# A change to a kernel

A Trainium2 kernel in raw Bass. Each change is traced through the code before it is run; then its result is given, and at the end why.

## The inputs

From the reference program:

~~~python
kernel_name = 'mk_audio_tower_d4_tok_audfeat512_r4_7ce488'
~~~

The reference program's inputs, by name, type and shape:

~~~text
x: float32 [4, 750, 128]
L0_tok_weight: float32 [128, 384]
L0_tok_bias: float32 [128]
L0_attn_expand: float32 [128, 544]
L0_attn_project: float32 [256, 128]
L0_attn_position_bias_mult: float32 []
L0_ffn_gfc1_w: float32 [128, 128]
L0_ffn_gfc1_b: float32 [128]
L0_ffn_gfc2_w: float32 [8, 128]
L0_ffn_gfc2_b: float32 [8]
L0_ffn_W1: float32 [512, 128]
L0_ffn_b1: float32 [512]
L0_ffn_W2: float32 [128, 512]
L0_ffn_b2: float32 [128]
L0_ffn_ln_g: float32 [128]
L0_ffn_ln_b: float32 [128]
L0_ffn_tv_W1: float32 [8, 512, 128]
L0_ffn_tv_b1: float32 [8, 512]
L0_ffn_tv_W2: float32 [8, 128, 512]
L0_ffn_tv_b2: float32 [8, 128]
L0_ffn_tv_ln_g: float32 [8, 128]
L0_ffn_tv_ln_b: float32 [8, 128]
L1_attn_Wq: float32 [128, 128]
L1_attn_bq: float32 [128]
L1_attn_Wk: float32 [128, 128]
L1_attn_bk: float32 [128]
L1_attn_Wv: float32 [128, 128]
L1_attn_bv: float32 [128]
L1_attn_Wo: float32 [128, 128]
L1_attn_bo: float32 [128]
L1_ffn_gate_Wk: float32 [128, 128]
L1_ffn_gate_bk: float32 [128]
L1_ffn_expert_queries: float32 [8, 128]
L1_ffn_Wqkv: float32 [8, 384, 128]
L1_ffn_bqkv: float32 [8, 384]
L1_ffn_Wo: float32 [8, 128, 128]
L1_ffn_bo: float32 [8, 128]
L1_ffn_g1: float32 [8, 128]
L1_ffn_be1: float32 [8, 128]
L1_ffn_W1: float32 [8, 512, 128]
L1_ffn_bf1: float32 [8, 512]
L1_ffn_W2: float32 [8, 128, 512]
L1_ffn_bf2: float32 [8, 128]
L1_ffn_g2: float32 [8, 128]
L1_ffn_be2: float32 [8, 128]
L2_attn_Wq: float32 [128, 128]
L2_attn_Wk: float32 [128, 128]
L2_attn_Wv: float32 [128, 128]
L2_attn_W1: float32 [16, 256]
L2_attn_b1: float32 [16]
L2_attn_W2: float32 [1, 16]
L2_attn_b2: float32 [1]
L2_ffn_attn_w: float32 [128, 1]
L2_ffn_attn_b: float32 [1]
L2_ffn_gate_w: float32 [128, 8]
L2_ffn_gate_b: float32 [8]
L2_ffn_w1: float32 [8, 128, 512]
L2_ffn_b1: float32 [8, 512]
L2_ffn_w2: float32 [8, 512, 128]
L2_ffn_b2: float32 [8, 128]
L3_attn_Wq: float32 [1024, 128]
L3_attn_Wk: float32 [1024, 128]
L3_attn_Wv: float32 [1024, 128]
L3_attn_Wo: float32 [128, 1024]
L3_ffn_gate_w: float32 [128, 8]
L3_ffn_gate_b: float32 [8]
L3_ffn_w1: float32 [8, 128, 256]
L3_ffn_b1: float32 [8, 256]
L3_ffn_w2: float32 [8, 256, 128]
L3_ffn_b2: float32 [8, 128]
~~~

## The kernel

This version passes the check below. Parts that the changes do not touch are left out, as marked.

~~~python
from contextlib import ExitStack, contextmanager
from dataclasses import dataclass
import concourse.bass as bass
from concourse import mybir
F32 = mybir.dt.float32
BF16 = mybir.dt.bfloat16
ALU = mybir.AluOpType
ACT = mybir.ActivationFunctionType
X = mybir.AxisListType.X
XY = mybir.AxisListType.XY
B, T_IN, D = 4, 750, 128
CONTEXT = 3
T = T_IN - CONTEXT + 1
P = 128
NT = (T + P - 1) // P
TP = NT * P
H0 = 3 * P
HALVES = ((0, H0), (H0, T))
E = 8
# ... lines 20 to 22 left out
FT = F // P
F3 = 256
# ... lines 25 to 31 left out
WQ_BIAS, WQ_END = 384, 386
WR_O, WR_UP, WR_DOWN, WR_BIAS, WR_NORM, WR_END = 0, 128, 640, 1154, 1159, 1161
# ... lines 34 to 36 left out
W4_UP, W4_DOWN, W4_BIAS, W4_END = 0, 256, 512, 515
# ... lines 38 to 53 left out
    at, out = 0, {}
# ... lines 55 to 88 left out
        self.engine, self.per_turn, self.n, self.loops = engine, per_turn, {}, []
    def now(self, name):
        value = self.n.get(name, 0)
        for register, loop in self.loops:
            per = self.per_turn.get((self.engine, loop, name), 0)
            if per:
                value = register * per + value
        return value
    def take(self, name, count=1):
        self.n[name] = self.n.get(name, 0) + count
        return self.now(name)
    @contextmanager
    def loop(self, eng, name, turns, entered):
        before = dict(self.n)
# ... lines 103 to 168 left out
    half, rest = divmod(rest, HALF)
# ... lines 170 to 188 left out
    now, before, after, keys = e < RUN, e > 0, e + 1 < RUN, e + 2 < RUN
# ... lines 190 to 263 left out
TANH_SLOTS = 3
X_SLOT, Y_SLOT = 0, 1
def last_attention_entries():
    out = [("query", 0, None), ("value", 0, None)]
    for e in range(E):
        for u in (5, 3, 4, 0):
            out.append(("score", e, u))
        if e + 1 < E:
            out.append(("query", e + 1, None))
        out.append(("score", e, 1))
        if e + 1 < E:
            out.append(("value", e + 1, None))
        out.append(("score", e, 2))
# ... lines 277 to 285 left out
def slot_before(i):
    return max((j for j in range(i) if slot_of(LAST[j]) == slot_of(LAST[i])), default=None)
def last_attention_cost(i):
    tiles = [last_entry(i - lag)[2] for lag in (0, SPREAD_LAG, WEIGH_LAG)]
    fill, spread, weigh = (0 if u is None else u + 1 for u in tiles)
    more = {"query": 1.4, "value": 1.2}.get(last_entry(i)[0], 0.2)
# ... lines 292 to 297 stand in the diff
        steps += [(("add", u, q), 3.95) for u in range(NT) for q in range(4)]
        steps += [(("add", NT, q), cost) for q, cost in enumerate((3.0, 1.5, 1.5, 4.0))]
        steps += norm_steps("h", *([(("fuse", EARLY), 12.0)] if b == 0 else []))
        return steps + [(("pool", 0), 3.0), (("pool", 1), 4.0), (("pool", 2), 1.5),
                        (("gate", 0), 3.0), (("gate", 1), 3.5)]
    if part == 1:
        steps = []
        for e in range(E):
            steps += [(("up2", e, i), 1.35) for i in range(FT)] + [(("down2", e, i), 2.6) for i in range(2)]
        steps.append((("back2",), 3.0))
        return steps + norm_steps("h", *([(("fuse", LATE), 12.0)] if b == 0 else []))
    if part == 2:
        return [(("last", i), last_attention_cost(i)) for i in range(len(LAST) + WEIGH_LAG)]
    steps = norm_steps("h") + [(("logits",), 1.2)]
    for e in range(E + 1):
# ... lines 313 to 324 stand in the diff
    for b, part in parts:
        steps, done = tail_steps(b, part), 0.0
        whole = sum(cost for _, cost in steps)
        for step, cost in steps:
            out.append(((done + cost / 2) / whole, b, part, step))
            done += cost
    return [(b, part, step) for _, b, part, step in sorted(out, key=lambda entry: entry[0])]
# ... lines 332 to 338 left out
class TailLane:
# ... lines 340 to 343 left out
    xT: object
    QT: object
# ... lines 346 to 361 left out
    gates: object
# ... lines 363 to 365 left out
def audio_tower(nc, A, per_turn):
    with ExitStack() as ctx:
        def sb(name, shape, dt=F32):
            return ctx.enter_context(nc.sbuf_tensor(name, shape, dt))
        S = {name: ctx.enter_context(nc.semaphore(name)) for name in SEMAPHORES}
        ps = ctx.enter_context(nc.psum_tensor("ps", [P, 8, 512], F32))
# ... lines 372 to 379 left out
        xT = sb("xT", [P, TP + CONTEXT - 1])
# ... lines 381 to 387 left out
        QT = sb("QT", [P, 2, TP])
# ... lines 389 to 431 left out
        gates = sb("gates", [P, 8, B * NT])
# ... lines 433 to 469 left out
        fourth_w = shared[:, 0:E * W4_END].rearrange("p (e n) -> p e n", e=E)
# ... lines 471 to 478 left out
        ident, ones = C("ident"), C("ones")
# ... lines 480 to 483 left out
        def tile_of(ap, t):
            return ap[:, t * P:(t + 1) * P]
        def flat(ap):
            return ap[:, :, :].rearrange("p t d -> p (t d)")
# ... lines 488 to 500 left out
        def small(k):
            if k == 0:
                return dict(spread=spread[:, :], hqb=hqb[:, :], top=top[:, :], neg_top=neg_top[:, :],
                            total=total[:, :], rtotal=rtotal[:, :], gating=(lg, lg2, ex, pick, cand, m1[:, 0:NT]),
                            gates=gates[:, :, 0:NT], gcol=gcol[:, :])
            at = 5 * G
            return dict(spread=wr[:, 0:P], hqb=wr[:, P:P + TP // 8], top=wrow[:, at:at + 2],
# ... lines 508 to 510 left out
                        gates=gates[:, :, NT:2 * NT], gcol=wrow[:, at + 20:at + 20 + NT])
# ... lines 512 to 514 left out
        tails = (
# ... lines 516 to 518 left out
            TailLane(1, h=tokens(piece(k_room, 0)), hn=tokens(piece(k_room, 1)), xn=tokens(piece(k_room, 2)),
                     xT=piece(k_room, 3), QT=(piece(q_room, 1), piece(q_room, 2)),
# ... lines 521 to 525 left out
        def planes4(lane, e, f):
            return (flat(lane.V[0]), flat(lane.V[1]), lane.probs[0], lane.probs[1])[2 * (e % 2) + f]
        def slot_banks(entry):
            return (2, 3) if slot_of(entry) == Y_SLOT else (0, 2)
        def slot_ap(entry, keys):
            first, end = slot_banks(entry)
# ... lines 532 to 548 left out
        def _(sp):
# ... lines 550 to 568 left out
            def load_x(b):
                lane = lanes[b % LANES]
                sp.wait_ge(S["x_free"], n.take("x_free"))
                sp.dma_start(lane.xT[:, 0:T_IN], A["xT"][b, :, :]).then_inc(S[f"x_loaded{lane.k}"], 16)
            def spill(first):
                for b in range(first, first + LANES):
                    sp.wait_ge(S["h_ready"], n.take("h_ready"))
                    sp.dma_start(saved["h"][b, :, :], flat(lanes[b % LANES].h)).then_inc(S["h_spilled"], 16)
                    if b + LANES < B:
                        load_x(b + LANES)
                for b in range(first, first + LANES):
                    sp.wait_ge(S["front_done"], n.take("front_done"))
                    sp.dma_start(saved["xn"][b, :, :], flat(lanes[b % LANES].xn)).then_inc(S["front_spilled"], 16)
                    sp.dma_start(saved["xT"][b, :, :], lanes[b % LANES].xT_).then_inc(S["front_spilled"], 16)
# ... lines 583 to 585 left out
            def spill_merged(b):
                sp.wait_ge(S["merged"], n.take("merged"))
                sp.dma_start(saved["h"][b, :, :], flat(h)).then_inc(S["merged_spilled"], 16)
                sp.wait_ge(S["merged_spilled"], n.take("merged_spilled", 16))
            def load_hn(b):
                sp.dma_start(flat(tails[b % 2].hn), saved["h"][b, :, :]).then_inc(S[f"hn_loaded_{b % 2}"], 16)
# ... lines 592 to 599 left out
            def experts():
                for e in range(-1, RUN + 1):
# ... lines 602 to 605 left out
                    for what, *at in expert_steps(e):
                        n.take("ring_done", ENTRIES.get(what, 0))
                        if what == "values" and at[1] == 1:
# ... lines 609 to 614 left out
                            if first_of_stage(x + 1):
                                sp.dma_start(xT_, saved["xT"][batch_of(x + 1), :, :]).then_inc(S["xt_loaded"], 16)
                            if first_of_stage(e - 1):
                                spill_merged(batch_of(e - 2))
                                sp.dma_start(flat(h), saved["h"][batch_of(e - 1), :, :]).then_inc(S["h_loaded"], 16)
# ... lines 620 to 626 left out
                        elif what == "merge" and at[1] == 0 and e < RUN:
                            sp.wait_ge(S["wr_free"], n.take("wr_free"))
                            load_wr(e)
                            if first_of_stage(e):
                                sp.wait_ge(S["base_ready"], n.now("base_ready"))
                                sp.dma_start(flat(xn), saved["xn"][batch_of(e), :, :]).then_inc(S["base_loaded"], 16)
# ... lines 633 to 661 left out
            sp.dma_start(fourth_w, A["l4"].rearrange("e p n -> p e n")).then_inc(S["fourth_loaded"], 16)
# ... lines 663 to 672 left out
        def _(pool):
# ... lines 674 to 695 left out
            def affine(buf, scale, bias, done):
# ... lines 697 to 699 left out
                pool.drain().then_inc(S[done], 1)
# ... lines 701 to 746 left out
        def _(pe):
# ... lines 748 to 762 left out
            def feat(blocks, rhs, wait=True):
                base = n.now("feat_done")
                i = 0
                for w in blocks:
                    m = w.shape[1]
                    for lo, hi in HALVES:
                        if i >= 4:
                            pe.wait_ge(S["feat_done"], base + (i - 3))
                        pe.matmul(ps[0:m, i % 4, 0:hi - lo], w, rhs[:, lo:hi], start=True, stop=True)\
                            .then_inc(S["feat_ready"], 1)
                        i += 1
                n.take("feat_done", i)
                if wait:
                    pe.wait_ge(S["feat_done"], n.now("feat_done"))
            def tok(tiles, products, done, width=D):
                base = n.now(done)
                for t in range(tiles):
                    if t >= 4:
                        pe.wait_ge(S[done], base + (t - 3))
# ... lines 782 to 785 left out
                pe.wait_ge(S[done], n.take(done, tiles))
# ... lines 787 to 830 left out
            def fuse(heads):
                base, at = n.now("fuse_done"), {}
                for i, (what, e) in enumerate(fuse_steps(heads)):
                    w, out = third_w[:, e, :], ps[:, i % 4, :]
                    at[what, e] = i
                    if i >= 4:
                        pe.wait_ge(S["fuse_done"], base + (i - 3))
# ... lines 838 to 840 left out
                    else:
                        pe.wait_ge(S["fuse_done"], base + (at["turned", e] + 1))
# ... lines 843 to 848 left out
            def experts():
# ... lines 850 to 858 left out
                def pair():
# ... lines 860 to 863 left out
                    first = 2 + 2 * ((turns["pair"] - 1) % 2)
# ... lines 865 to 916 left out
                def turned(src, ready, key):
                    pe.wait_ge(S[ready], n.take(ready))
# ... lines 919 to 1015 left out
            def front(lane):
                x_loaded, operand_ready = f"x_loaded{lane.k}", f"operand_ready{lane.k}"
                xT_ = lane.xT_
                def operand():
                    pe.wait_ge(S[operand_ready], n.take(operand_ready))
# ... lines 1021 to 1077 left out
            def tail():
                base = {}
                def operand(k):
                    pe.wait_ge(S[f"operand_ready_{k}"], n.take(f"operand_ready_{k}"))
# ... lines 1082 to 1090 left out
                def done(k, count):
                    if count > 0:
                        pe.wait_ge(S[f"feat_done_{k}"], base[k] + count)
                def mixed(lane, k, part):
# ... lines 1095 to 1098 left out
                    for i in range(4 * part, 4 * part + 4):
                        done(k, i - 2)
                        out = ps[:, 5 + i % 3, :]
                        if i < 6:
                            lo, hi = HALVES[i % 2]
                            pe.matmul(out[:, 0:hi - lo], C(("hq2", "hk2", "q2")[i // 2]), lane.xT[:, lo:hi],
                                      start=True, stop=True).then_inc(S[f"feat_ready_{k}"], 1)
                        else:
# ... lines 1107 to 1109 left out
                            mm.then_inc(S[f"tok_ready_{k}"], 1)
# ... lines 1111 to 1138 left out
                def add(lane, k, u, q):
                    if u == 0:
                        if q == 1:
                            done(k, 6)
                            pe.wait_ge(S[f"tok_done_{k}"], n.take(f"tok_done_{k}", 2))
# ... lines 1144 to 1166 left out
                def pool(lane, k, i):
                    if i == 0:
                        x_copied(k)
                        pe.wait_ge(S[f"heads_done_{k}"], n.take(f"heads_done_{k}"))
                        for half, (lo, hi) in enumerate(HALVES):
                            pe.matmul(ps[:, 5 + half, 0:hi - lo], pool_w[:, :], lane.xT[:, lo:hi], start=True, stop=True)\
                                .then_inc(S[f"feat_ready_{k}"], 1)
                        n.take(f"feat_done_{k}", 2)
                    elif i == 2:
                        operand(k)
                        pe.matmul(ps[:, 7, 0:8], lane.spread, C("gate_w2"), start=True, stop=True)\
                            .then_inc(S[f"tok_ready_{k}"], 1)
                def job(k, i, bank, terms, half):
                    lo, hi = HALVES[half]
                    for c, (w, rhs) in enumerate(terms):
                        mm = pe.matmul(ps[:, bank, 0:hi - lo], w, rhs[:, lo:hi], start=(c == 0),
                                       stop=(c == len(terms) - 1))
                    mm.then_inc(S[f"feat_ready_{k}"], 1)
                def second(lane, k, what, e, i):
                    w, first = wts[:, e % 2, :], 2 * (FT + 1) * e
                    if e == 0 and what == "up2" and i == 0:
                        pe.wait_ge(S[f"feat_done_{k}"], n.now(f"feat_done_{k}"))
                        pe.wait_ge(S[f"tok_done_{k}"], n.take(f"tok_done_{k}"))
# ... lines 1190 to 1204 left out
                def back2(k):
                    operand(k)
                    for half in range(2):
                        for t in range(3):
                            mm = pe.transpose(ps[:, 5 + half, t * P:(t + 1) * P], tile_of(sum2, 3 * half + t), ident)
                        mm.then_inc(S[f"tok_ready_{k}"], 1)
                    n.take(f"tok_done_{k}", 2)
                def last(lane, k, i):
                    if i == 0:
                        x_copied(k)
                        pe.wait_ge(S[f"tok_done_{1 - k}"], n.now(f"tok_done_{1 - k}"))
                        pe.wait_ge(S[f"feat_done_{1 - k}"], n.now(f"feat_done_{1 - k}"))
                        base["slot", k] = n.now(f"slot_done_{k}")
                    def slot_done(entry):
                        pe.wait_ge(S[f"slot_done_{k}"], base["slot", k] + entry + 1)
                    at = i - SPREAD_LAG
                    turned_tiles = last_entry(at)[2] + 1 if last_entry(at)[0] == "score" else 0
                    def spread(half):
                        for j in range(3 * half, min(3 * half + 3, turned_tiles)):
                            mm = pe.transpose(ps[:, SPREAD_BANK, (j % 3) * P:(j % 3 + 1) * P],
                                              last_probs(lane, at)[:, j * P:(j + 1) * P], ident)
# ... lines 1226 to 1249 left out
                    first = slot_banks(entry)[0]
                    if what == "query":
                        for half, (lo, hi) in enumerate(HALVES):
                            mm = pe.matmul(ps[:, first + half, 0:hi - lo], fused[:, e, 0:P], lane.xT[:, lo:hi],
                                           start=True, stop=True)
                    elif what == "value":
                        for t in range(NT):
                            mm = pe.matmul(ps[:, first + t // 3, t % 3 * P:(t % 3 + 1) * P], tile_of(lane.xT, t),
                                           fused[:, e, P:2 * P], start=True, stop=True)
                    elif what == "score":
# ... lines 1260 to 1262 left out
                        for a in range(keys // width):
                            pe.matmul(ps[:, first + a, 0:width], tile_of(lane.QT[e % 2], u),
                                      lane.xT[:, a * width:(a + 1) * width], start=True, stop=False,
# ... lines 1266 to 1268 left out
                        mm = pe.matmul(ps[:, first + keys // width - 1, lo:hi], identb[:, :], maskb[:, 2 * P:2 * P + left],
# ... lines 1270 to 1273 left out
                    if i == len(LAST) + WEIGH_LAG - 1:
                        n.take(f"heads_done_{k}")
                def logits(lane, k):
                    x_copied(k)
                    for t in range(NT):
# ... lines 1279 to 1308 stand in the diff
                        turn(lane, k, 0 if part == 3 else 5)
                    elif what == "mixed":
                        mixed(lane, k, *at)
                    elif what == "add":
                        add(lane, k, *at)
                    elif what == "pool":
# ... lines 1315 to 1322 left out
                        second(lane, k, what, *at)
                    elif what == "back2":
                        back2(k)
                    elif what == "last":
                        last(lane, k, *at)
                    elif what == "logits":
# ... lines 1329 to 1336 stand in the diff
            n = Tally("scalar", per_turn)
            def turned(dst):
                act.wait_ge(S["turned1"], n.take("turned1"))
                act.activation(dst[:, H0:T], ps[:, 5, 0:T - H0], ACT.Copy).then_inc(S["copied1"], 1)
            def turned_x(lane):
                for half, (lo, hi) in enumerate(HALVES):
                    act.wait_ge(S["xn_turned"], n.take("xn_turned"))
                    act.activation(lane.xT_[:, lo:hi], ps[:, 4 + half, 0:hi - lo], ACT.Copy)\
                        .then_inc(S["xn_copied"], 1)
            def feat(blocks, half_sum=half_sum):
                i = 0
                for func, dst, opts in blocks:
                    for half, (lo, hi) in enumerate(HALVES):
                        act.wait_ge(S["feat_ready"], n.take("feat_ready"))
                        more = {"accum_out": half_sum[:, half:half + 1]} if "sums" in opts else {}
                        for out in [dst] + opts.get("also", []):
                            last = act.activation(out[:, lo:hi], ps[0:dst.shape[0], i % 4, 0:hi - lo], func,
                                                  bias=opts.get("bias", 0.0), scale=opts.get("scale", 1.0), **more)
                        last.then_inc(S["feat_done"], 1)
                        i += 1
# ... lines 1357 to 1359 left out
            def values(dst, tiles=NT):
                for t in range(tiles):
                    act.wait_ge(S["tok_ready"], n.take("tok_ready"))
                    act.activation(dst[:, t, :], ps[:, 4 + t % 4, 0:D], ACT.Copy).then_inc(S["tok_done_a"], 1)
            def attention(spec):
                def exponentials(u):
# ... lines 1366 to 1369 left out
                    act.activation(dst, src, ACT.Exp, bias=neg_top[:, u % 2:u % 2 + 1],
                                   scale=1.0 if spec.mask else spec.scale,
                                   accum_out=total[:, u % 4:u % 4 + 1]).then_inc(S["probs_ready"], 1)
                def copy_half(u):
                    tiles = len(key_tiles(spec.keys(u)))
                    if tiles > 3:
                        act.wait_ge(S["turned1"], n.take("turned1"))
                        act.activation(flat(probsT[:, 3:tiles, :]), ps[:, 5, 0:(tiles - 3) * P], ACT.Copy)\
# ... lines 1378 to 1387 left out
            def fuse(heads):
                for i, (what, e) in enumerate(fuse_steps(heads)):
                    act.wait_ge(S["fuse_ready"], n.take("fuse_ready"))
                    dst = natural[:, e % 2, :] if what == "turned" else fused[:, e, :]
                    act.activation(dst, ps[:, i % 4, 0:dst.shape[1]], ACT.Copy).then_inc(S["fuse_done"], 1)
            def experts():
# ... lines 1394 to 1417 left out
                def lifts(half):
                    lo, hi = HALVES[half]
                    act.wait_ge(S["group_ready"], n.take("group_ready"))
                    act.activation(lift[:, lo:hi], ps[:, 6, 0:hi - lo], ACT.Copy).then_inc(S["lifted"], 1)
                def keys(x, i):
# ... lines 1423 to 1426 left out
                    bias = wq[:, WQ_BIAS + i // 2:WQ_BIAS + i // 2 + 1]
# ... lines 1428 to 1443 left out
                for e in range(-1, RUN + 1):
                    for what, *at in expert_steps(e):
# ... lines 1446 to 1457 left out
                        elif what == "turn_x1":
                            halves(attT, ACT.Identity, scale=wr[:, WR_NORM:WR_NORM + 1],
                                   bias=wr[:, WR_NORM + 1:WR_NORM + 2])
# ... lines 1461 to 1468 left out
            act.activation(C("rel"), C("rel"), ACT.Sigmoid, bias=R("mult")).then_inc(S["decay_ready"], 1)
            def front(lane):
                act.wait_ge(S["lane_free"], n.take("lane_free"))
                for t in range(NT):
                    act.wait_ge(S["tok_ready"], n.take("tok_ready"))
                    act.activation(lane.h[:, t, :], ps[:, 4 + t % 4, 0:D], ACT.Relu).then_inc(S["tok_done_a"], 1)
# ... lines 1475 to 1479 left out
                for t in range(NT):
                    act.wait_ge(S["tok_ready"], n.take("tok_ready"))
                    act.activation(lane.y[:, t, :], ps[:, 4 + t % 4, P:2 * P], ACT.Gelu)
                    act.activation(V[:, t, :], ps[:, 4 + t % 4, 0:P], ACT.Copy).then_inc(S["tok_done_a"], 1)
# ... lines 1484 to 1492 left out
                act.activation(lane.merged[:, 0:F], ps[:, 5 + lane.k, :], ACT.Copy).then_inc(S["first_merged"], 1)
# ... lines 1494 to 1511 left out
            def tail():
                used = {}
                def feat(k, dst, src, func, **more):
                    act.wait_ge(S[f"feat_ready_{k}"], n.take(f"feat_ready_{k}"))
                    act.activation(dst, src, func, **more).then_inc(S[f"feat_done_{k}"], 1)
# ... lines 1517 to 1520 left out
                def mixed(lane, k, part):
                    for i in range(4 * part, min(4 * part + 4, 6)):
# ... lines 1523 to 1528 left out
                        else:
                            feat(k, lane.QT[0][:, lo:hi], src, ACT.Copy, scale=float(D) ** -0.5)
                def exponentials(lane, k):
                    act.wait_ge(S[f"max_ready_{k}"], n.take(f"max_ready_{k}"))
                    act.activation(cut(lane.probs[0][:, 0:T], T), ps[:, 5:7, 0:T // 2], ACT.Exp, bias=lane.neg_top[:, 0:1],
                                   accum_out=lane.total[:, 0:1]).then_inc(S[f"probs_ready_{k}"], 1)
                def add(lane, k, u, q):
# ... lines 1536 to 1544 left out
                    for i, (g, _) in enumerate(quad):
                        if q == 1 and u and i == 2:
                            exponentials(lane, k)
                        last = act.activation(tanh_buffers[4 * (s % TANH_SLOTS) + i][:, 0:T], lane.QT[1][:, 0:T], ACT.Tanh,
                                              bias=lane.hqb[:, u * (P // 8) + g:u * (P // 8) + g + 1])
                    if quad:
                        last.then_inc(S["hidden_ready"], 1)
                    elif q == 1:
                        exponentials(lane, k)
                def pool(lane, k, i):
                    if i == 0:
                        for half, (lo, hi) in enumerate(HALVES):
                            feat(k, hid[:, 0, lo:hi], ps[:, 5 + half, 0:hi - lo], ACT.Copy)
                    elif i == 1:
                        act.wait_ge(S[f"logits_ready_{k}"], n.take(f"logits_ready_{k}"))
                        act.activation(hid[:, 1, 0:T], hid[:, 0, 0:T], ACT.Exp, bias=lane.pooled[:, 1:2],
# ... lines 1561 to 1566 left out
                def second(k, what, e, i):
                    first, bias = 2 * (FT + 1) * e, wts[:, e % 2, W2_BIAS:W2_END]
                    if what == "up2":
                        for at in (2 * i, 2 * i + 1):
                            half, f = divmod(at, FT)
                            lo, hi = HALVES[half]
                            feat(k, hid[:, f, lo:hi], ps[:, 4 + (first + at) % 4, 0:hi - lo], ACT.Gelu,
                                 bias=bias[:, f:f + 1])
                    else:
                        lo, hi = HALVES[i]
                        feat(k, outs2[e % 2][:, lo:hi], ps[:, 4 + (first + 2 * FT + i) % 4, 0:hi - lo], ACT.Gelu,
                             bias=bias[:, FT:FT + 1])
                def last(lane, k, i):
                    what, e, u = last_entry(i - SPREAD_LAG)
                    if what == "score" and u >= 3:
                        act.wait_ge(S[f"spread1_{k}"], n.take(f"spread1_{k}"))
                        act.activation(flat(last_probsT(lane, i - SPREAD_LAG)[:, 3:u + 1, :]), ps[:, SPREAD_BANK, 0:(u - 2) * P], ACT.Copy)\
# ... lines 1584 to 1588 left out
                    first = slot_banks(entry)[0]
                    if what == "score":
# ... lines 1591 to 1593 left out
                        act.activation(cut(last_probs(lane, i)[:, 0:keys], keys), slot_ap(entry, keys), ACT.Exp,
                                       bias=lane.neg_top[:, at:at + 1], scale=float(D) ** -0.5,
                                       accum_out=lane.total[:, unit % 4:unit % 4 + 1]).then_inc(S[f"slot_done_{k}"], 1)
                        return
                    act.wait_ge(S[f"slot_ready_{k}"], n.now(f"slot_ready_{k}"))
                    if what == "query":
                        for half, (lo, hi) in enumerate(HALVES):
                            copy = act.activation(lane.QT[e % 2][:, lo:hi], ps[:, first + half, 0:hi - lo], ACT.Copy)
                    else:
# ... lines 1603 to 1618 stand in the diff
                    if what == "turn":
                        turn(lane, k, 0 if part == 3 else 5)
                    elif what == "mixed":
                        mixed(lane, k, *at)
                    elif what == "add":
                        add(lane, k, *at)
                    elif what == "pool":
                        pool(lane, k, *at)
                    elif what == "gate" and at[0] == 0:
                        gate(lane, k, 1 if part == 0 else NT)
                    elif what == "fuse":
                        fuse(at[0])
                    elif what in ("up2", "down2"):
                        second(k, what, *at)
                    elif what == "back2":
# ... lines 1634 to 1641 stand in the diff
            n = Tally("vector", per_turn)
            def over(ap, tiles, width):
                return ap.unsqueeze(1).to_broadcast([P, tiles, width])
            def ready():
                v.drain().then_inc(S["operand_ready"], 1)
            def norm_parts(src, dst, measured=False, lane=lanes[0]):
# ... lines 1648 to 1669 left out
            def turned(dst):
                v.wait_ge(S["turned0"], n.take("turned0"))
                v.tensor_copy(dst[:, 0:H0], ps[:, 4, 0:H0]).then_inc(S["copied0"], 1)
            def tok(tiles, use, done=True):
# ... lines 1674 to 1684 left out
            def attention(spec, dst):
# ... lines 1686 to 1698 left out
                def copy_half(u):
                    tiles = min(3, len(key_tiles(spec.keys(u))))
                    v.wait_ge(S["turned0"], n.take("turned0"))
                    v.tensor_copy(flat(probsT[:, 0:tiles, :]), ps[:, 4, 0:tiles * P]).then_inc(S["copied0"], 1)
# ... lines 1703 to 1760 left out
            def experts():
                turns = {"pair": 0}
                def entry():
                    v.wait_ge(S["peak_ready"], n.take("peak_ready"))
                    turns["pair"] += 1
                    first = 2 + 2 * ((turns["pair"] - 1) % 2)
# ... lines 1767 to 1779 left out
                def divide(g):
# ... lines 1781 to 1786 left out
                    for a in range(2):
                        last = v.tensor_tensor(
# ... lines 1789 to 1793 left out
                    last.then_inc(S["peak_done"], 1)
                    if g == 1:
                        v.drain().then_inc(S["att_ready"], 1)
                def add_product(base):
                    v.wait_ge(S[base], n.take(base))
                    src = entry()
                    halves = [flat(buf).rearrange("p (a n) -> p a n", a=2) for buf in (y, x1)]
                    v.tensor_tensor(halves[0], src[:, :, 0:H0], halves[1], ALU.add).then_inc(S["peak_done"], 1)
                    v.drain()
                def merge(x, i):
# ... lines 1804 to 1811 left out
                    if i == 2:
                        last = v.drain()
                        if x % E == E - 1:
                            last.then_inc(S["merged"], 1)
# ... lines 1816 to 1874 left out
            for i, name in enumerate(("hq2", "hk2", "q2")):
                last = v.tensor_copy(C(name), ps[:, 1, i * P:(i + 1) * P])
            last.then_inc(S["fold_done"], 1)
            def front(lane, b):
                h, xn, x1, y, merged, g8, pooled, half_sum = (lane.h, lane.xn, lane.x1, lane.y, lane.merged, lane.g8,
                                                              lane.pooled, lane.half_sum)
                def ready():
                    v.drain().then_inc(S[f"operand_ready{lane.k}"], 1)
# ... lines 1883 to 1973 left out
            def tail():
                gating = {}
                def ready(k, name="operand_ready"):
                    v.drain().then_inc(S[f"{name}_{k}"], 1)
# ... lines 1978 to 1991 left out
                def turn(lane, k, bank):
                    v.wait_ge(S[f"turned0_{k}"], n.take(f"turned0_{k}"))
                    v.tensor_copy(lane.xT[:, 0:H0], ps[:, bank, 0:H0]).then_inc(S[f"copied0_{k}"], 1)
# ... lines 1995 to 1997 left out
                def mixed(lane, k, part):
                    if part == 0:
                        pairs = flat(lane.probsT).rearrange("p (g j) -> p g j", j=8)
                        parts_of = lane.probs[0].rearrange("p (g j) -> p g j", j=8)
                        for half, (lo, hi) in enumerate(((0, P // 8), (P // 8, TP // 8))):
                            v.wait_ge(S[f"feat_done_{k}"], n.take(f"feat_done_{k}"))
# ... lines 2004 to 2010 left out
                    for i in (6, 7):
                        v.wait_ge(S[f"tok_ready_{k}"], n.take(f"tok_ready_{k}"))
                        some = slice(3 * (i - 6), 3 * (i - 6) + 3)
                        v.tensor_copy(flat(lane.V[0][:, some, :]), ps[:, 5 + i % 3, 0:H0]).then_inc(S[f"tok_done_{k}"], 1)
# ... lines 2015 to 2048 left out
                def pool(lane, k, i):
                    pooled = lane.pooled
                    if i == 0:
                        v.wait_ge(S[f"feat_done_{k}"], n.take(f"feat_done_{k}", 2))
# ... lines 2053 to 2058 left out
                    elif i == 1:
                        v.wait_ge(S[f"exps_ready_{k}"], n.take(f"exps_ready_{k}"))
                        v.tensor_tensor(hid[:, 2, 0:T], hid[:, 1, 0:T], lane.xT[:, 0:T], ALU.mult)
# ... lines 2062 to 2068 left out
                        ready(k)
                    else:
                        v.wait_ge(S[f"tok_ready_{k}"], n.take(f"tok_ready_{k}"))
                        v.tensor_tensor(lane.gating[0][:, 0, :], ps[:, 7, 0:8], R("gate_b2"), ALU.add)\
                            .then_inc(S[f"tok_done_{k}"], 1)
                        v.drain()
                def gate(lane, k, part, i):
                    if i == 0:
                        gating[k] = gating_parts(1 if part == 0 else NT, part == 0, *lane.gating, lane.gates, f"_{k}")
                    next(gating[k])
                def merge2(lane, k, e):
                    column(lane, e, 1)
                    v.wait_ge(S[f"feat_done_{k}"], n.take(f"feat_done_{k}", 2 * (FT + 1)))
# ... lines 2082 to 2087 left out
                def back2(lane, k):
                    merge2(lane, k, E - 1)
                    ready(k)
                    for half in range(2):
                        v.wait_ge(S[f"tok_ready_{k}"], n.take(f"tok_ready_{k}"))
                        some = slice(3 * half, 3 * half + 3)
                        v.tensor_tensor(flat(lane.h[:, some, :]), ps[:, 5 + half, 0:H0], flat(lane.h[:, some, :]), ALU.add)\
                            .then_inc(S[f"tok_done_{k}"], 1)
                    v.drain()
                def last(lane, k, i):
                    what, e, u = last_entry(i - SPREAD_LAG)
                    if what == "score":
                        tiles = min(3, u + 1)
                        v.wait_ge(S[f"spread0_{k}"], n.take(f"spread0_{k}"))
                        v.tensor_copy(flat(last_probsT(lane, i - SPREAD_LAG)[:, 0:tiles, :]),
# ... lines 2103 to 2120 left out
                        v.tensor_scalar(lane.neg_top[:, at:at + 1], lane.top[:, at:at + 1], -float(D) ** -0.5, None,
                                        ALU.mult).then_inc(S[f"max_ready_{k}"], 1)
                    if i == len(LAST) + WEIGH_LAG - 1:
                        v.drain()
                def logits(lane, k):
                    v.wait_ge(S[f"tok_ready_{k}"], n.take(f"tok_ready_{k}"))
# ... lines 2127 to 2139 stand in the diff
                        v.drain()
                v.sem_inc(S["shared_free"], 1)
                for buf in (tails[1].xT, *tails[1].QT, *tails[1].probs):
                    v.memset(buf[:, T:TP], 0.0)
                for b, part, (what, *at) in TAIL:
                    lane, k = tails[b % 2], b % 2
# ... lines 2146 to 2153 left out
                    elif what == "turn":
                        turn(lane, k, 0 if part == 3 else 5)
                    elif what == "mixed":
                        mixed(lane, k, *at)
                    elif what == "add":
                        add(b, lane, k, *at)
                    elif what == "pool":
# ... lines 2161 to 2166 stand in the diff
                        back2(lane, k)
                    elif what == "last":
# ... lines 2169 to 2178 stand in the diff
    import numpy as np
    f32 = np.float32
    def down(w, tiles):
        return w.T.reshape(tiles, P, -1).transpose(1, 0, 2).reshape(P, -1)
    def columns(b, tiles):
        return b.reshape(tiles, P).T
# ... lines 2185 to 2196 left out
    const = {
        "ident": np.eye(P, dtype=f32), "ones": np.ones((P, P), f32),
# ... lines 2199 to 2234 left out
    for e in range(E):
        wq, wk, wv = a["L1_ffn_Wqkv"][e].reshape(3, D, D)
        bq, bk, bv = a["L1_ffn_bqkv"][e].reshape(3, D)
        l1.append(np.concatenate([places_first(wq).T, places_first(wk).T, wv.T,
# ... lines 2239 to 2241 left out
        l1r.append(np.concatenate([bv, a["L1_ffn_bo"][e], a["L1_ffn_g1"][e], a["L1_ffn_be1"][e],
                                   a["L1_ffn_g2"][e], a["L1_ffn_be2"][e]]))
    out = {
# ... lines 2245 to 2249 left out
        "xT": a["x"].transpose(0, 2, 1),
# ... lines 2251 to 2273 left out
~~~

## The check

Each version is built for the chip and then run in the instruction-level simulator with its race detector on. The run must end, and the outputs must be finite and agree with the reference within bounds. A version can fail by a data race, a semaphore race, a deadlock, NaN or inf, wrong values, a read of memory that it has not written, or a refusal by the build. The simulator fills memory that was never written with NaN and refuses most reads of bytes that still belong to an earlier tile.

## Change 1, to the kernel above

~~~diff
--- before.py
+++ after.py
@@ -292,6 +292,7 @@
     return more + 0.22 * fill + 0.16 * spread + 0.25 * weigh
 def norm_steps(source, *between):
     return [(("measure", source), 2.5), *between, (("normalise", source), 3.5), (("turn",), 1.5)]
+BIAS_AT = 4
 def tail_steps(b, part):
     if part == 0:
         steps = norm_steps("hn") + [(("mixed", i), 3.0) for i in range(2)]
@@ -313,12 +314,14 @@
         for half in range(2):
             if e < E:
                 steps.append((("up4", e, half), 1.35))
+            if (e, half) == (BIAS_AT + 1, 0):
+                steps.append((("bias", 1), 0.8))
             if e:
-                steps.append((("back4", e - 1, half), 0.8))
+                steps.append((("down4", e - 1, half), 1.2))
+            if (e, half) == (BIAS_AT, 1):
+                steps.append((("bias", 0), 0.8))
             if e == 0:
                 steps.append((("gate", half), 0.2))
-        if e < E:
-            steps += [(("down4", e, half), 1.3) for half in range(2)]
     return steps + [(("final",), 0.5)]
 def woven(*parts):
     out = []
@@ -1279,30 +1282,53 @@
                         pe.matmul(ps[:, 3, 8 * t:8 * t + 8], onerow, row(R("gate_b3")), start=True, stop=False)
                         mm = pe.matmul(ps[:, 3, 8 * t:8 * t + 8], tile_of(lane.xT, t), C("gate_w3"), start=False, stop=True)
                     mm.then_inc(S[f"tok_ready_{k}"], 1)
+                    n.take(f"tok_done_{k}")
                     base[k] = n.now(f"feat_done_{k}")
-                    n.take(f"feat_done_{k}", 6 * E)
+                    n.take(f"feat_done_{k}", 4 * E)
                 def fourth(lane, k, what, e, half):
-                    w, first, tiles = fourth_w[:, e, :], 6 * e, F3 // P
+                    w, first, tiles = fourth_w[:, e, :], 4 * e, F3 // P
                     if what == "up4":
                         if lane.k == 0 and n.now("fourth_loaded") == 0:
                             pe.wait_ge(S["fourth_loaded"], n.take("fourth_loaded", 16))
                         for f in range(tiles):
                             at = first + 2 * half + f
-                            done(k, at - 2)
-                            job(k, at, at % 3, [(w[:, W4_UP + f * P:W4_UP + (f + 1) * P], lane.xT)], half)
+                            done(k, at - 1)
+                            job(k, at, at % 2, [(w[:, W4_UP + f * P:W4_UP + (f + 1) * P], lane.xT)], half)
                     else:
-                        at = first + 4 + half
-                        done(k, max(first + 2 * (half + 1), at - 2))
-                        job(k, at, at % 3, [(w[:, W4_DOWN + f * P:W4_DOWN + (f + 1) * P], planes4(lane, e, f))
-                                            for f in range(tiles)], half)
-                def back4(lane, k, e, half):
-                    pe.wait_ge(S[f"tok_done_{k}"], n.take(f"tok_done_{k}"))
-                    done(k, 6 * e + 4 + half + 1)
-                    for t in range(3):
-                        mm = pe.transpose(ps[:, 3, t * P:(t + 1) * P], tile_of(lane.QT[e % 2], 3 * half + t), ident)
-                    mm.then_inc(S[f"tok_ready_{k}"], 1)
-                    if (e, half) == (E - 1, 1):
+                        done(k, first + 2 * (half + 1))
+                        out = tokens_bank(k, half)
+                        for i in range(3):
+                            t = 3 * half + i
+                            for f in range(tiles):
+                                mm = pe.matmul(out[:, i * P:(i + 1) * P], tile_of(planes4(lane, e, f), t),
+                                               w[:, W4_DOWN + f * P:W4_DOWN + (f + 1) * P],
+                                               start=(f == 0), stop=(f == tiles - 1))
+                        mm.then_inc(S[f"tok_ready_{k}"], 1)
+                def tokens_bank(k, half):
+                    if n.now(f"tok_done_{k}") > 1:
+                        pe.wait_ge(S[f"tok_done_{k}"], n.now(f"tok_done_{k}") - 1)
+                    n.take(f"tok_done_{k}")
+                    return ps[:, 2 + half, :]
+                def bias(lane, k, i):
+                    if i == 0:
+                        operand(k)
+                        pe.wait_ge(S[f"tok_done_{k}"], n.now(f"tok_done_{k}"))
+                        for half in range(2):
+                            for t in range(3):
+                                mm = pe.transpose(ps[0:E, 2 + half, t * P:(t + 1) * P], lane.gates[:, :, 3 * half + t], ident)
+                            if half == 0:
+                                mm = pe.transpose(ps[0:E, 2, 3 * P:4 * P], fourth_w[:, :, W4_END - 1], ident)
+                            mm.then_inc(S[f"feat_ready_{k}"], 1)
+                        base[k] += 2
+                        n.take(f"feat_done_{k}", 2)
+                        return
+                    done(k, 4 * (BIAS_AT + 1))
+                    for half in range(2):
                         n.take(f"tok_done_{k}")
+                        for t in range(3):
+                            mm = pe.matmul(ps[:, 2 + half, t * P:(t + 1) * P], tile_of(lane.QT[half][0:E], t),
+                                           lane.QT[0][0:E, 3 * P:4 * P], start=True, stop=True)
+                        mm.then_inc(S[f"tok_ready_{k}"], 1)
                 for b, part, (what, *at) in TAIL:
                     lane, k = tails[b % 2], b % 2
                     if what == "turn":
@@ -1329,8 +1355,8 @@
                         logits(lane, k)
                     elif what in ("up4", "down4"):
                         fourth(lane, k, what, *at)
-                    elif what == "back4":
-                        back4(lane, k, *at)
+                    elif what == "bias":
+                        bias(lane, k, *at)
             tail()
         @block.scalar
         def _(act):
@@ -1603,16 +1629,12 @@
                         copy = act.activation(flat(lane.V[e % 2]).rearrange("p (a n) -> p a n", a=2),
                                               ps[:, first:first + 2, 0:H0], ACT.Copy)
                     copy.then_inc(S[f"slot_done_{k}"], 1)
-                def fourth(lane, k, what, e, half):
+                def fourth(lane, k, e, half):
                     lo, hi = HALVES[half]
                     tiles, bias = F3 // P, fourth_w[:, e, W4_BIAS:W4_END]
-                    if what == "up4":
-                        for f in range(tiles):
-                            feat(k, planes4(lane, e, f)[:, lo:hi], ps[:, (6 * e + 2 * half + f) % 3, 0:hi - lo], ACT.Relu,
-                                 bias=bias[:, f:f + 1])
-                    else:
-                        feat(k, lane.QT[e % 2][:, lo:hi], ps[:, (6 * e + 4 + half) % 3, 0:hi - lo], ACT.Identity,
-                             bias=bias[:, tiles:tiles + 1])
+                    for f in range(tiles):
+                        feat(k, planes4(lane, e, f)[:, lo:hi], ps[:, (4 * e + 2 * half + f) % 2, 0:hi - lo], ACT.Relu,
+                             bias=bias[:, f:f + 1])
                 load_exp()
                 for b, part, (what, *at) in TAIL:
                     lane, k = tails[b % 2], b % 2
@@ -1634,8 +1656,11 @@
                         load_exp()
                     elif what == "last":
                         last(lane, k, *at)
-                    elif what in ("up4", "down4"):
-                        fourth(lane, k, what, *at)
+                    elif what == "up4":
+                        fourth(lane, k, *at)
+                    elif what == "bias" and at[0] == 0:
+                        feat(k, lane.QT[0][0:E, 0:4 * P], ps[0:E, 2, 0:4 * P], ACT.Copy)
+                        feat(k, lane.QT[1][0:E, 0:3 * P], ps[0:E, 3, 0:3 * P], ACT.Copy)
             tail()
         @block.vector
         def _(v):
@@ -2127,13 +2152,13 @@
                     v.tensor_copy(lane.gating[0][:, :, :], ps[:, 3, 0:8 * NT].rearrange("p (t e) -> p t e", e=8))\
                         .then_inc(S[f"tok_done_{k}"], 1)
                     v.drain()
-                def back4(lane, k, e, half):
+                def down4(lane, k, e, half):
                     if half == 0:
                         column(lane, e, NT)
                     v.wait_ge(S[f"tok_ready_{k}"], n.take(f"tok_ready_{k}"))
                     for i in range(3):
                         t = 3 * half + i
-                        last = v.scalar_tensor_tensor(lane.h[:, t, :], ps[:, 3, i * P:(i + 1) * P],
+                        last = v.scalar_tensor_tensor(lane.h[:, t, :], ps[:, 2 + half, i * P:(i + 1) * P],
                                                       lane.gcol[:, t:t + 1], lane.h[:, t, :], ALU.mult, ALU.add)
                     last.then_inc(S[f"tok_done_{k}"], 1)
                     if half:
@@ -2161,6 +2186,8 @@
                         pool(lane, k, *at)
                     elif what == "gate":
                         gate(lane, k, part, *at)
+                        if part == 3 and at[0] == 1:
+                            ready(k)
                     elif what == "up2" and at[0] and at[1] == 1:
                         merge2(lane, k, at[0] - 1)
                     elif what == "back2":
@@ -2169,10 +2196,17 @@
                         last(lane, k, *at)
                     elif what == "logits":
                         logits(lane, k)
-                    elif what == "back4":
-                        back4(lane, k, *at)
+                    elif what == "down4":
+                        down4(lane, k, *at)
+                    elif what == "bias" and at[0] == 1:
+                        for half in range(2):
+                            v.wait_ge(S[f"tok_ready_{k}"], n.take(f"tok_ready_{k}"))
+                            some = slice(3 * half, 3 * half + 3)
+                            v.tensor_tensor(flat(lane.h[:, some, :]), ps[:, 2 + half, 0:H0], flat(lane.h[:, some, :]),
+                                            ALU.add).then_inc(S[f"tok_done_{k}"], 1)
+                        v.drain()
                     elif what == "final":
-                        n.take(f"feat_done_{k}", 6 * E)
+                        n.take(f"feat_done_{k}", 4 * E + 2)
                         v.drain().then_inc(S[f"h_final_{k}"], 1)
             tail()
 def _layout(a):
~~~

### Trace

1. Hunks in order.
- `tail_steps`: `BIAS_AT = 4`; `back4` and the old `down4` slots go, `down4(e-1, half)` takes their place; `bias` 0 and 1 are added.
- PE `logits`: takes one `tok_done_k` without waiting; takes `4 * E` of `feat_done_k`.
- PE `fourth`: up jobs on banks 0 and 1; down products go straight to token layout in banks 2 and 3.
- PE `bias`: transposes of gates and of down biases into partitions 0:8 of banks 2 and 3, then eight-row products.
- Scalar: `fourth` keeps only Relu; two copies into `QT[0]`, `QT[1]`.
- Vector: `down4` reads bank `2 + half`; an extra `ready(k)` after gate 1; bias adds into `h`; `final` takes `4 * E + 2`.

2. Step order. At e=0: up4(0,0), gate 0, up4(0,1), gate 1. At e=1: up4(1,0), down4(0,0), up4(1,1), down4(0,1). At e=4: up4(4,0), down4(3,0), up4(4,1), down4(3,1), bias 0. At e=5: up4(5,0), bias 1, down4(4,0), up4(5,1), down4(4,1). At e=8 only the down4(7) halves remain. PE, Scalar and Vector walk the one `TAIL` list, so their orders per lane agree.

3. Up jobs. Job `at = 4*e + 2*half + f` uses bank `at % 2`, whose last reader was job at-2, feat number at-1. `done(k, at - 1)` waits exactly that: at=2 waits 1, at=17 waits 16. Scalar reads `(4 * e + 2 * half + f) % 2`, the same bank. This closes.

4. Does `base[k] += 2` keep later waits right? Before bias 0 there are 20 feats; the two bias copies make 22. Job 20 waits base+2+19 = original 21, and its bank needs 19. Job 21 waits 22 and needs 20. down4(4,0) waits 18+2 = 20 and needs jobs 16 and 17, counts 17 and 18. down4(5,0) waits 22+2 = 24, which is 20 jobs, 2 copies and jobs 20 and 21. The last, down4(7,1), waits 32+2 = 34, the total. Vector takes `4 * E + 2` = 34. Scalar takes 32+2 `feat_ready_k`; PE raises 34, with bias 0 after up4(4,1) on both. The counts close.

5. Can Scalar overwrite planes that a down product still reads? up4(e+1) writes the parity that down4(e-1) reads. PE issues up4(e+1,0) after down4(e-1,1), and Scalar waits for its `feat_ready`. The Trainium skill's TensorE page says matmuls start and complete in program order, so the reads are over. In the other direction, down4 half 0 needs columns 0:384, jobs first and first+1, covered by `first + 2`; half 1 needs 384:768, covered by `first + 4`. Closed.

6. down4 half 1 now reads columns 748:768 of the planes, which up4 does not write. For V the earlier "value" copy fills it from `ps[:, first:first + 2, 0:H0]`, all 768 columns, finite. For lane 1's probs the memset `buf[:, T:TP]` covers them. Lane 0's initial fill of probs is in left-out lines. Each stationary column yields only its own token row, so these 20 columns reach only rows past T. No fault is visible.

7. Operands of down4: stationary [128 features, 128 tokens], moving [128 features, 128 d]; the product is tokens by d, what `back4` had after its transpose. The f=0 matmul starts and f=1 accumulates before the next column group opens, so one group's bit clear cannot damage an open sum. Each half writes 384 columns of one bank.

8. Token semaphores. Let M count `tok_done_k` after logits. down4(0,0) waits M-1 and writes bank 2; logits used bank 3, so waiting for logits is not needed. down4(0,1) sees M+1, waits M, so logits' bank 3 read is done. down4(1,0) sees M+2, waits M+1, the Vector read of bank 2 from down4(0,0). Alternation holds: each wait omits only the latest half, which sits in the other bank.

9. Was bank 2 free of earlier work at down4(0,0)? The old job 2 wrote bank 2 with `done(k, 0)`, no wait, in up4(0,1), earlier than this point. The new first write comes later in the same PE queue and the stage still occupies banks 0 to 3, so no new foreign bank is entered. The other lane's `last` waits `tok_done_{1 - k}` and `feat_done_{1 - k}`, both fully taken by the new code.

10. bias 0. `operand(k)` pairs with the new `ready(k)` after gate 1, behind a drain, so gates have landed. Then the wait on the full `tok_done_k` frees banks 2 and 3. fourth_w was waited for by PE at its first up job. `gates[:, :, t]` is [128, 8], transposed to [8, 128]; `fourth_w[:, :, 514]` is the third bias column, the down bias the old code used. Bank 2 gets 512 columns, exactly 2 KiB. The increment follows the fourth transpose.

11. Scalar copies bank 2 rows 0:8 to `QT[0][0:8, 0:512]` and bank 3 to `QT[1][0:8, 0:384]`. Meanwhile PE, for this lane, only writes bank 3 (before its own increment) or banks 0 and 1. No collision. The QT space was the old down output, so its earlier attention readers on PE precede the transposes in order.

12. bias 1. `done(k, 20)` is base+22: both copies done, so reading QT and overwriting banks 2 and 3 are safe. tok_done needed no further wait because bias 0 drained it and no down4 lies between. Local slices: `tile_of(lane.QT[half][0:E], t)` gives tiles 0 to 2 for tokens 3*half+t; moving is columns 384:512, the bias. K=8, both operands on partitions 0:8. down4(4,0) then sees N+2, waits N+1, bias half 0 added; down4(4,1) waits N+2, half 1 added.

13. Vector: down4(3,1) ends with a drain, then the bias adds take `tok_ready` twice, then a drain, then down4(4,0). PE raises tok_ready 1+16+2 = 19 times; Vector takes 1+16+2 and returns 19, while PE's takes are also 19. `tensor_tensor` has one PSUM input. h is read only after a drain.

14. Is the mathematics kept? The old sum was gate times (product + bias); the new is gate times product, plus the sum of gates times bias over eight experts. Whether `column` only picks gates is in left-out lines; `down4` scales by `lane.gcol`, consistent with that. A later gate rewrite follows Vector's wait on bias 1's tok_ready, which is behind the transposes on PE.

15. Weighing. Waits, banks, shapes and counts all close. The riskiest access is the transposed gates through QT and banks 2 and 3, closed by `done(k, 4 * (BIAS_AT + 1))` with base raised by 2. What remains is the unseen fill of lane 0's probs padding and the body of `column`. The forecast is a pass.

Verdict before the run: it passes the check (chance of passing: 88 in 100).

### Result

The version passed the check. It also gave the right result on a Trainium2 chip.

## Why change 1 passed

A near version failed with a data race:

~~~text
PsumBankConflict: PSUM bank conflict (core 0): DVE READ(ps) and the earlier PE WRITE(ps) both use PSUM bank 3, partitions 0-31, and nothing orders them: the earlier instruction is PE instruction #14034 and engine DVE is only synchronized with PE instructions through #14024.
Prior Instruction I-23383 :  PE Matmult out=[dt.float32@ps_set+1792:[[4096, 128], [1, 128]]] in=[dt.float32@QT_set+384:[[1536, 8], [1, 128]], dt.float32@QT_set+1024:[[1536, 8], [1, 128]]] start_tensor_calc=True stop_tensor_calc=True tile_size=(32, 128) tile_position=(0, 0)  update:S[tok_ready_0]++1
[cut]
~~~

From that version to this one:

~~~diff
--- before.py
+++ after.py
@@ -315,10 +315,12 @@
             if e < E:
                 steps.append((("up4", e, half), 1.35))
+            if (e, half) == (BIAS_AT + 1, 0):
+                steps.append((("bias", 1), 0.8))
             if e:
                 steps.append((("down4", e - 1, half), 1.2))
+            if (e, half) == (BIAS_AT, 1):
+                steps.append((("bias", 0), 0.8))
             if e == 0:
                 steps.append((("gate", half), 0.2))
-            if e == BIAS_AT:
-                steps.append((("bias", half), 0.8))
     return steps + [(("final",), 0.5)]
 def woven(*parts):
@@ -1321,5 +1323,5 @@
                         n.take(f"feat_done_{k}", 2)
                         return
-                    done(k, 4 * (BIAS_AT + 1) - 2)
+                    done(k, 4 * (BIAS_AT + 1))
                     for half in range(2):
                         n.take(f"tok_done_{k}")
~~~

The weak spot is `bias` 1. It writes banks 2 and 3 with `n.take(f"tok_done_{k}")` and no wait on that semaphore. It therefore relies on the full wait in `bias` 0, `pe.wait_ge(S[f"tok_done_{k}"], n.now(f"tok_done_{k}"))`, with no `down4` of the lane in between.

The placement lines keep that true. `(e, half) == (BIAS_AT, 1)` puts `bias` 0 after `down4(3, 1)`, and `(e, half) == (BIAS_AT + 1, 0)` puts `bias` 1 before `down4(4, 0)`.

The near version placed them by `if e == BIAS_AT:`, giving `bias` 0, `up4(4, 1)`, `down4(3, 1)`, `bias` 1. The blamed Matmult, with eight rows, output `ps_set+1792` and `S[tok_ready_0]++1`, is the last product of `bias` 1 in bank 3. The Vector read is that of `down4(3, 1)`, synchronized only through `#14024`, before PE `#14034`: Vector's own bank 3 read for `bias` 1 waits for this Matmult's increment, and `bias` 0 had waited for every earlier Vector read of the lane.

The message states the rule: the two accesses share a bank and nothing orders them. The Trainium skill's PSUM page adds that such a pair collides on a chip when the two accesses run at the same time. The changed `done` count only follows the move: two jobs more now precede the copies. The old count already covered both copies in the old order, so it is not the fault.

The trace in hindsight. The forecast was right. Step 12 decided it: "tok_done needed no further wait because bias 0 drained it and no down4 lies between" is the very condition that the near version broke, and step 2 gives the order that makes it true. Recounted: 34 feats, 19 `tok_ready` increments and 19 takes agree with the code.

Step 6 left lane 0's initial probs fill open, and step 14 inferred `column` from left-out lines. The pass, with the right result on the chip, shows that neither spoils this run.

To carry over. When a step that reuses PSUM banks takes its reader count without waiting, check in the step list that no other writer of those banks, unless its readers are waited for separately, falls between it and the earlier full wait it relies on.
